# A change to a kernel

A Trainium2 kernel in raw Bass. Each change is traced through the code before it is run; then its result is given, and at the end why.

## The inputs

From the reference program:

~~~python
kernel_name = 'mk_prb_d1_jaxref_r4_3e92ba'
~~~

The reference program's inputs, by name, type and shape:

~~~text
L0_attn_u: float32 [16, 1024, 256]
L0_attn_in_proj_w: float32 [1156, 256]
L0_attn_conv_w: float32 [640, 4]
L0_attn_conv_b: float32 [640]
L0_attn_dt_bias: float32 [4]
L0_attn_A_log: float32 [4]
L0_attn_D: float32 [4]
L0_attn_x_norm_w: float32 [256]
L0_attn_x_norm_b: float32 [256]
L0_attn_rms_w: float32 [512]
L0_attn_out_proj_w: float32 [256, 512]
L0_ffn_w_gate: float32 [704, 256]
L0_ffn_w_up: float32 [704, 256]
L0_ffn_w_down: float32 [256, 704]
~~~

## The kernel

This version passes the check below. Parts that the changes do not touch are left out, as marked.

~~~python
from contextlib import ExitStack
import concourse.bass as bass
from concourse import mybir
F32 = mybir.dt.float32
U32 = mybir.dt.uint32
ALU = mybir.AluOpType
ACT = mybir.ActivationFunctionType
AX = mybir.AxisListType
P = 128
TILES = 4
BLOCK = P * TILES
HALVES = 2
TAPS = 4
FP4 = 16
EPS = 1e-5
ROUND = 1.5 * 2.0 ** 22
EXPONENT = 0x7F800000
JUST_BELOW = 1.0 - 2.0 ** -24
SIXTH = 1.0 / 6.0
class Place:
    def __init__(self, seq, off):
        self.seq, self.off = seq, off
    def count(self, per, extra):
        return self.seq * (HALVES * per) + (self.off * per + extra)
    def plus(self, n):
        return Place(self.seq, self.off + n)
class Signal:
    def __init__(self, sem, per, unit=1):
        self.sem, self.per, self.unit = sem, per, unit
        self.credit = per * unit
    def at(self, place, n=None):
        n = self.per - 1 if n is None else n
        return self.sem, place.count(self.per * self.unit, (self.per + n + 1) * self.unit)
# ... lines 34 to 43 left out
        self.before = list(self.per)
# ... lines 45 to 50 left out
    def of(self, *name):
        return self.slot[name][0]
    def filled(self, place, *name):
        b, i = self.slot[name]
        return self.filled_sem[b], place.count(self.per[b], self.before[b] + i + 1)
    def emptied(self, place, *name):
        b, i = self.slot[name]
        signal, ahead, n = self.read_by[self.order[b][i - 1]]
        return signal.at(place.plus(ahead - (i == 0)), n)
    def setup_filled(self, n):
        b, i = self.setup[n]
        return self.filled_sem[b], i + 1
def build(nc, u, in_proj_w, conv_w, conv_b, dt_bias, A_log, D_skip, x_norm_w, x_norm_b, rms_w,
          out_proj_w, w_gate, w_up, w_down, out):
    SEQS, LEN, DIM = u.shape
    INNER = out_proj_w.shape[1]
    HEADS = A_log.shape[0]
    FF = w_gate.shape[0]
    CONV = conv_w.shape[0]
    STATE = (CONV - INNER) // 2
    KT = DIM // P
    ZT = INNER // P
    XT = CONV // P
    assert LEN == HALVES * BLOCK and INNER == HEADS * P and HEADS == ZT and 2 * STATE == P
    MT = ZT + XT + 1
    DT0 = INNER + CONV
    FT = -(-FF // P)
    FR = FF - (FT - 1) * P
    FH = FF // 2
    WB = DIM // FP4
    HB = FF // FP4
    u_rows = u.rearrange("s (f t p) d -> s f p t d", p=P, t=TILES)
    out_rows = out.rearrange("s (f t p) d -> s f p t d", p=P, t=TILES)
    with ExitStack() as ctx:
        def sb(name, shape, dt=F32):
            return ctx.enter_context(nc.sbuf_tensor(name, shape, dt))
        def sem(name):
            return ctx.enter_context(nc.semaphore(name))
# ... lines 89 to 94 left out
        after = sb("after", [P, P])
# ... lines 96 to 165 left out
        banks = [ctx.enter_context(nc.psum_tensor(f"bank{b}", [P, 512], F32)) for b in range(8)]
        jobs, turns = [], [0, 1, 2, 3, 4, 5, 6, 7]
        def job(*name):
            jobs.append((name, turns[0]))
            turns.append(turns.pop(0))
        def ffn_jobs(t):
            for j in range(2):
                job("gate", t, j)
                job("up", t, j)
# ... lines 175 to 219 left out
        scratch = xraw[:, :, :, :].rearrange("p a m i -> p (a m i)")
        assert a_end <= 4 * part and max(a_end - a_gate, MT * DIM) <= HALVES * XT * (TAPS - 1 + BLOCK)
        moves = []
        for k in range(KT):
# ... lines 224 to 243 left out
        def signal(name, per, unit=1):
            return Signal(sem(name), per, unit)
# ... lines 246 to 341 left out
        def blocks(eng, body):
            with eng.Fori(0, SEQS - 1) as seq:
                for half_ in range(HALVES):
                    body(Place(seq, half_), half_, True)
            for half_ in range(HALVES):
                body(Place(SEQS - 1, half_), half_, half_ < HALVES - 1)
# ... lines 348 to 350 left out
        def _(sp):
# ... lines 352 to 362 left out
            sp.dma_start(raw_out, out_proj_w.rearrange("(m p) d -> p m d", p=P)).then_inc(weights_in, 16)
            def body(at, h, more):
                if more:
                    nxt = at.plus(1)
                    sp.wait_ge(*out_done.at(at.plus(-1)))
                    sp.sem_inc(waited, 1)
# ... lines 369 to 382 left out
        def _(pe):
# ... lines 384 to 400 left out
            def turn(at, name, source, ready):
                for k in range(KT):
                    pe.wait_ge(*ready.at(at))
                    pe.wait_ge(*bank.emptied(at.plus(-1), "next", name, k))
                    for t in range(TILES):
                        mm = nc.tensor.transpose(banks[bank.of("next", name, k)][:, t * P:(t + 1) * P],
                                                 source[:, t, k * P:(k + 1) * P], ident[:, :])
                    mm.then_inc(bank.filled_sem[bank.of("next", name, k)], 1)
            def in_proj(at, name, col, m):
                b = bank.of(name, m)
                pe.wait_ge(*bank.emptied(at, name, m))
                for k in range(KT):
                    mm = nc.tensor.matmul(banks[b][:, :], win_t[:, k, col:col + P], u2t[:, k, :],
                                          start=(k == 0), stop=(k == KT - 1))
                mm.then_inc(bank.filled_sem[b], 1)
            def ffn_up(at, t):
                for j in range(2):
                    for name, c0 in (("gate", j * FH), ("up", FF + j * FH)):
                        b = bank.of(name, t, j)
                        pe.wait_ge(*bank.emptied(at, name, t, j))
                        for k in range(KT):
                            mm = nc.tensor.matmul(banks[b][:, 0:FH], xqt[:, k, t * P:(t + 1) * P],
                                                  wgu_t[:, k, c0:c0 + FH], start=(k == 0), stop=(k == KT - 1))
                        mm.then_inc(bank.filled_sem[b], 1)
            xv3 = xv[:, :].rearrange("p (t d) -> p t d", t=TILES)
            turn(start, "u", u2n, u2n_done)
            turn(start, "q", xv3, xq_done)
            def body(at, h, more):
                pe.wait_ge(*u2t_done.at(at))
                pe.wait_ge(*bank.emptied(at, "dt"))
# ... lines 431 to 465 left out
                def scan_out(t):
                    first = h == 0 and t == 0
                    b = bank.of("y", t)
                    pe.wait_ge(*xdt_done.at(at, t))
# ... lines 470 to 488 left out
                def h_turn(t):
                    pe.wait_ge(*hq_done.at(at, t))
                    for part_, ks in ((0, range(0, 4)), (1, range(4, FT))):
                        b = bank.of("ht", t, part_)
                        pe.wait_ge(*bank.emptied(at, "ht", t, part_))
                        for q, k in enumerate(ks):
                            w = P if k < FT - 1 else FR
                            mm = nc.tensor.transpose(banks[b][0:w, q * P:(q + 1) * P],
                                                     hv[:, t % 2, k * P:k * P + w], ident[:, :])
                        mm.then_inc(bank.filled_sem[b], 1)
                def output(t):
                    b = bank.of("sumsq", t)
                    pe.wait_ge(*gsq_done.at(at, t))
                    pe.wait_ge(*bank.emptied(at, "sumsq", t))
                    for m in range(ZT):
                        mm = nc.tensor.matmul(banks[b][:, 0:1], gsq[:, t % 2, m], ones[:, 0:1],
                                              start=(m == 0), stop=(m == ZT - 1))
                    mm.then_inc(bank.filled_sem[b], 1)
                    b = bank.of("out", t)
                    pe.wait_ge(*bank.emptied(at, "out", t))
                    for m in range(ZT):
                        nc.tensor.matmul(banks[b][:, 0:DIM], g[:, t % 2, m], wout_t[:, m, :],
                                         start=(m == 0), stop=(m == ZT - 1))
                    pe.wait_ge(*ht_done.at(at, 2 * t + 1))
                    for k in range(FT):
                        w = P if k < FT - 1 else FR
                        mm = nc.tensor.matmul(banks[b][:, DIM:2 * DIM], ht[0:w, t % 2, k, :], wdown_t[0:w, k, :],
                                              start=(k == 0), stop=(k == FT - 1))
                    mm.then_inc(bank.filled_sem[b], 1)
                scan_in(0)
                for t in range(TILES):
                    if t < TILES - 1:
                        ffn_up(at, t + 1)
                    if t == TILES - 2 and more:
                        turn(at.plus(1), "u", u2n, u2n_done)
                    if t == TILES - 1 and more:
                        turn(at.plus(1), "q", xv3, xq_done)
                    if t < TILES - 1:
                        scan_in(t + 1)
                    scan_out(t)
                    if t:
                        output(t - 1)
                    h_turn(t)
                output(TILES - 1)
            blocks(pe, body)
        @blk.scalar
        def _(act):
            for s in (xc_round, u2t_done, xqt_done, dte_done, dtl_done, xraw_done, tap3_done, decay_done, carry_done, zs_done,
                      xc_done, xd_done, sg_done, hc_done, ht_done, gsq_done):
                act.sem_inc(s.sem, s.credit)
            for dst, src in ((xw_bc, x_norm_w), (xb_bc, x_norm_b), (rw_bc, rms_w), (d_bc, D_skip), (a_bc, A_log)):
                act.dma_start(dst[:, :], src.unsqueeze(0).broadcast_to((P, src.shape[0]))).then_inc(params_in, 16)
            act.dma_start(cw[:, :, :], conv_w.rearrange("(m p) j -> p m j", p=P)).then_inc(params_in, 16)
            act.dma_start(cb[:, :], conv_b.rearrange("(m p) -> p m", p=P),
                          allow_slow_non_contiguous=True).then_inc(params_in, 16)
            act.dma_start(dtb4[:, :], dt_bias.unsqueeze(1)).then_inc(params_in, 16)
            act.wait_ge(params_in, 8 * 16)
            act.activation(a_bc[:, :], a_bc[:, :], ACT.Exp).then_inc(a_exp, 1)
            for n, (srcs, width, rows, dst) in enumerate(moves):
                if n % 2:
                    act.wait_ge(*bank.setup_filled(n))
                    act.activation(dst, banks[bank.setup[n][0]][0:rows, 0:width], ACT.Copy).then_inc(moved[1], 1)
            def turned(at, name, dst, done, guard):
                for k in range(KT):
                    b = bank.of("next", name, k)
                    act.wait_ge(*bank.filled(at.plus(-1), "next", name, k))
                    if guard is not None:
                        act.wait_ge(*guard)
                    act.activation(dst[:, k, :], banks[b][:, :], ACT.Copy).then_inc(done.sem, 1)
            def x_round(at):
                act.wait_ge(*xe_done.at(at))
                act.activation(xe[:, :], xe[:, :], ACT.Relu, bias=round_bias[:, 0:1], scale=ROUND).then_inc(xc_round.sem, 1)
            def gates(at, t):
                for j in range(2):
                    b = bank.of("gate", t, j)
                    act.wait_ge(*bank.filled(at, "gate", t, j))
                    act.wait_ge(*(h_done.at(at, 2 * t - 2 + j) if t else h_done.at(at.plus(-1), 2 * TILES - 2 + j)))
                    act.activation(sg[:, j * FH:(j + 1) * FH], banks[b][:, 0:FH], ACT.Silu).then_inc(sg_done.sem, 1)
            act.wait_ge(consts_done, 4)
            x_round(start)
            turned(start, "u", u2t, u2t_done, None)
            turned(start, "q", xqt, xqt_done, None)
            def h_round(at, t):
                act.wait_ge(*he_done.at(at, t))
                act.activation(he[:, t % 2], he[:, t % 2], ACT.Relu, bias=round_bias[:, 0:1], scale=ROUND).then_inc(hc_done.sem, 1)
            def body(at, h, more):
                if h:
                    act.wait_ge(*xraw_done.at(at.plus(-1)))
                    act.wait_ge(*tap_done.at(at.plus(-1)))
                    act.activation(xraw[:, 1, :, 0:TAPS - 1], xraw[:, 0, :, BLOCK:], ACT.Copy).then_inc(halo_done, 1)
                for n, m in enumerate(x_order):
                    b = bank.of("x", m)
                    act.wait_ge(*bank.filled(at, "x", m))
                    if n == 0:
                        act.wait_ge(*tap_done.at(at.plus(-1)))
                        act.wait_ge(*bank.filled(at.plus(-1), "score", TILES - 1))
                        act.wait_ge(*c_moved.at(at.plus(-1)))
                        act.wait_ge(*xd_done.at(at.plus(-1)))
                    act.activation(xraw[:, h, m, TAPS - 1:], banks[b][:, :], ACT.Identity,
                                   bias=bias[:, ZT + m:ZT + m + 1]).then_inc(xraw_done.sem, 1)
                    act.activation(xc[:, m, :], banks[b][:, :], ACT.Identity, bias=bias_tap[:, m:m + 1],
                                   scale=cw[:, m, TAPS - 1:TAPS]).then_inc(tap3_done.sem, 1)
                    if n == 0:
                        act.wait_ge(*minus_abs_done.at(at))
                        act.activation(dte[:, :], dtn[:, :], ACT.Exp).then_inc(dte_done.sem, 1)
                    if n == 1:
                        act.wait_ge(*one_plus_done.at(at))
                        act.activation(dtl[:, :], dtw[:, :], ACT.Ln).then_inc(dtl_done.sem, 1)
                for t in range(TILES):
                    b = bank.of("seg", t)
                    act.wait_ge(*bank.filled(at, "seg", t))
                    if t == 0:
                        act.wait_ge(*att_done.at(at.plus(-1)))
                        act.wait_ge(*bw_done.at(at.plus(-1)))
                        act.wait_ge(*ce_done.at(at.plus(-1)))
                        act.wait_ge(*kept_done.at(at.plus(-1)))
                    act.activation(decay[:, t].rearrange("p h i -> p (h i)"), banks[b][:, :], ACT.Exp).then_inc(decay_done.sem, 1)
                    b = bank.of("cum", t)
                    act.wait_ge(*bank.filled(at, "cum", t))
                    act.activation(carry[:, t].rearrange("p h i -> p (h i)"), banks[b][0:STATE, :], ACT.Exp).then_inc(carry_done.sem, 1)
                for n, m in enumerate(x_order):
                    act.wait_ge(*tap_done.at(at, (TAPS - 1) * (n + 1) - 1))
                    act.activation(xc[:, m, :], xc[:, m, :], ACT.Silu).then_inc(xc_done.sem, 1)
                gates(at, 0)
                for m in range(ZT):
                    if m == 0:
                        act.wait_ge(*yd_done.at(at.plus(-1)))
                    act.wait_ge(*xc_done.at(at, m + 1))
                    act.activation(xd[:, m, :], xc[:, m, :], ACT.Copy, scale=d_bc[:, m:m + 1]).then_inc(xd_done.sem, 1)
                for m in range(ZT):
                    b = bank.of("z", m)
                    act.wait_ge(*bank.filled(at, "z", m))
                    if m == 0:
                        act.wait_ge(*g_done.at(at.plus(-1)))
                    act.activation(zs[:, m, :], banks[b][:, :], ACT.Silu, bias=bias[:, m:m + 1]).then_inc(zs_done.sem, 1)
                    if m == 1:
                        h_round(at, 0)
                def square(t):
                    act.wait_ge(*g_done.at(at, t))
                    if t < 2:
                        act.wait_ge(*bank.filled(at.plus(-1), "sumsq", TILES - 2 + t))
                    else:
                        act.wait_ge(*bank.filled(at, "sumsq", t - 2))
                    act.activation(gsq[:, t % 2], g[:, t % 2], ACT.Square).then_inc(gsq_done.sem, 1)
                for t in range(TILES):
                    if t < TILES - 1:
                        gates(at, t + 1)
                    if t == 0 and more:
                        x_round(at.plus(1))
                    if t == TILES - 2 and more:
                        turned(at.plus(1), "u", u2t, u2t_done, bank.filled(at, "z", ZT - 1))
                    if t == TILES - 1 and more:
                        turned(at.plus(1), "q", xqt, xqt_done, bank.filled(at, "up", TILES - 1, 1))
                    if t < TILES - 1:
                        h_round(at, t + 1)
                    square(t)
                    for part_, k0, k1, rows in ((0, 0, 4, P), (1, 4, FT - 1, P), (1, FT - 1, FT, FR)):
                        b = bank.of("ht", t, part_)
                        act.wait_ge(*bank.filled(at, "ht", t, part_))
                        if t < 2:
                            act.wait_ge(*bank.filled(at.plus(-1), "out", TILES - 2 + t))
                        else:
                            act.wait_ge(*bank.filled(at, "out", t - 2))
                        c0 = (k0 - 4 * part_) * P
                        ins = act.activation(ht[0:rows, t % 2, k0:k1].rearrange("p k i -> p (k i)"),
                                             banks[b][0:rows, c0:c0 + (k1 - k0) * P], ACT.Copy)
                        if k1 != FT - 1:
                            ins.then_inc(ht_done.sem, 1)
            blocks(act, body)
        @blk.gpsimd
        def _(pool):
            for s in (rstd1_done, rstd2_done, xv_done, xq_done, da_done, da_upto_done, att_done, ce_done,
                      kept_done, hq_done, hv_done, rg_done):
                pool.sem_inc(s.sem, s.credit)
            pool.memset(raw_in[:, MT - 1], 0.0)
            pool.memset(raw_gate[:, FT - 1], 0.0)
            pool.memset(raw_up[:, FT - 1], 0.0).then_inc(zeros_done, 1)
            pool.memset(minus_half[:, :], -0.5)
            pool.memset(half[:, :], 0.5)
            pool.memset(ident[:, :], 0.0)
            pool.memset(upto[:, :], 1.0)
            pool.memset(after[:, :], 1.0)
            pool.memset(round_bias[:, :], -ROUND)
            pool.memset(ones[:, :], 1.0).then_inc(consts_done, 1)
            pool.wait_ge(consts_done, 1)
            pool.affine_select(out=ident[:, :], in_=ident[:, :], compare_op=ALU.not_equal, fill=1.0, base=0,
                               pattern=[[-1, P]], channel_multiplier=1).then_inc(consts_done, 1)
            pool.affine_select(out=upto[:, :], in_=upto[:, :], compare_op=ALU.is_ge, fill=0.0, base=0,
                               pattern=[[1, P]], channel_multiplier=-1).then_inc(consts_done, 1)
            pool.affine_select(out=after[:, :], in_=after[:, :], compare_op=ALU.is_ge, fill=0.0, base=-1,
                               pattern=[[-1, P]], channel_multiplier=1).then_inc(consts_done, 1)
            pool.wait_ge(norm_in, 1)
            pool.tensor_tensor(nsq[:, :], nsq[:, :], half[:, :], ALU.pow).then_inc(norm_root, 1)
            def roots(at):
                pool.wait_ge(*mv_done.at(at))
                pool.tensor_tensor(rstd1[:, :], ve[:, :], minus_half[:, 0:TILES], ALU.pow).then_inc(rstd1_done.sem, 1)
                pool.wait_ge(*var2_done.at(at))
                pool.tensor_tensor(rstd2[:, :], ve2[:, :], minus_half[:, 0:TILES], ALU.pow).then_inc(rstd2_done.sem, 1)
            def spread(x, n):
                return x.unsqueeze(2).broadcast_to((P, n, FP4))
            def x_over_scale(at):
                pool.wait_ge(*xscale_done.at(at))
                pool.wait_ge(*bank.filled(at.plus(-2), "next", "q", KT - 1))
                pool.tensor_tensor(xv[:, :].rearrange("p (b e) -> p b e", e=FP4),
                                   xn[:, :, :].rearrange("p t (b e) -> p (t b) e", e=FP4),
                                   spread(xrs[:, :], TILES * WB), ALU.mult).then_inc(xv_done.sem, 1)
            def x_times_scale(at):
                pool.wait_ge(*xround_done.at(at))
                v = xv[:, :].rearrange("p (b e) -> p b e", e=FP4)
                pool.tensor_tensor(v, v, spread(xs[:, :], TILES * WB), ALU.mult).then_inc(xq_done.sem, 1)
            roots(start)
            pool.wait_ge(*xscale_done.at(start))
            pool.tensor_tensor(xv[:, :].rearrange("p (b e) -> p b e", e=FP4),
                               xn[:, :, :].rearrange("p t (b e) -> p (t b) e", e=FP4),
                               spread(xrs[:, :], TILES * WB), ALU.mult).then_inc(xv_done.sem, 1)
            x_times_scale(start)
            def h_over_scale(at, t):
                pool.wait_ge(*hscale_done.at(at, t))
                v = hv[:, t % 2].rearrange("p (b e) -> p b e", e=FP4)
                pool.tensor_tensor(v, v, spread(hrs[:, t % 2], HB), ALU.mult).then_inc(hv_done.sem, 1)
            def h_times_scale(at, t):
                pool.wait_ge(*hround_done.at(at, t))
                v = hv[:, t % 2].rearrange("p (b e) -> p b e", e=FP4)
                pool.tensor_tensor(v, v, spread(hs[:, t % 2], HB), ALU.mult).then_inc(hq_done.sem, 1)
            def rms_root(at, t):
                pool.wait_ge(*rq_done.at(at, t))
                pool.tensor_tensor(rg[:, t % 2:t % 2 + 1], rq[:, t % 2:t % 2 + 1], minus_half[:, 0:1],
                                   ALU.pow).then_inc(rg_done.sem, 1)
            def body(at, h, more):
                pool.wait_ge(*dt_done.at(at))
                pool.tensor_tensor(da[:, :, :], dts[:, :, :], a_bc[:, :].unsqueeze(1).broadcast_to((P, TILES, HEADS)),
                                   ALU.mult).then_inc(da_done.sem, 1)
                pool.wait_ge(*da_done.at(at))
                for t in range(TILES):
                    if t == 0:
                        pool.wait_ge(*bank.filled(at.plus(-1), "cum", TILES - 1))
                    pool.tensor_tensor(da_upto[:, t], upto[:, :].unsqueeze(1).broadcast_to((P, HEADS, P)),
                                       da[:, t].unsqueeze(2).broadcast_to((P, HEADS, P)), ALU.mult).then_inc(da_upto_done.sem, 1)
                if more:
                    roots(at.plus(1))
                h_over_scale(at, 0)
                for t in range(TILES):
                    pool.wait_ge(*scm_done.at(at, t))
                    pool.wait_ge(*decay_done.at(at, t))
                    if t < 2:
                        pool.wait_ge(*bank.filled(at.plus(-1), "state", TILES - 2 + t))
                    else:
                        pool.wait_ge(*bank.filled(at, "state", t - 2))
                    pool.tensor_tensor(att[:, t % 2], decay[:, t], scm[:, t % 2].unsqueeze(1).broadcast_to((P, HEADS, P)),
                                       ALU.mult).then_inc(att_done.sem, 1)
                    pool.wait_ge(*carry_done.at(at, t))
                    pool.wait_ge(*c_moved.at(at))
                    pool.tensor_tensor(ce[:, t % 2], carry[:, t],
                                       ct[:, t * P:(t + 1) * P].unsqueeze(1).broadcast_to((STATE, HEADS, P)),
                                       ALU.mult).then_inc(ce_done.sem, 1)
                    if t == 0 and more:
                        x_over_scale(at.plus(1))
                    h_times_scale(at, t)
                    if h or t:
                        pool.wait_ge(*state_done.at(*((at, t - 1) if t else (at.plus(-1), TILES - 1))))
                        pool.tensor_tensor(kept[:, :, :], state[:, t % 2],
                                           carry[:, t, :, P - 1:P].broadcast_to((STATE, HEADS, P)),
                                           ALU.mult).then_inc(kept_done.sem, 1)
                    else:
                        pool.sem_inc(kept_done.sem, 1)
                    if t > 1:
                        rms_root(at, t - 2)
                    if t < TILES - 1:
                        h_over_scale(at, t + 1)
                    if t == 1 and more:
                        x_times_scale(at.plus(1))
                rms_root(at, TILES - 2)
                rms_root(at, TILES - 1)
            blocks(pool, body)
        @blk.vector
        def _(dve):
            for s in (stats_done, mv_done, var2_done, rstd12_done, xn_done, u2n_done, xamax_done, xs_done, xrs_done,
                      xscale_done, xe_done, xt_done, xround_done, dtr_done, minus_abs_done, one_plus_done, lost_done, dt_rest_done, dt_done, tap_done, h_done, hamax_done, hs_done, hrs_done,
                      hscale_done, he_done, htm_done, hround_done, xdt_done, scm_done, bw_done, rq_done, mix_done,
                      out_done, yd_done, g_done, state_done):
                dve.sem_inc(s.sem, s.credit)
            chain = [0]
            def link(ins):
                chain[0] += 1
                ins.then_inc(setup_dve, 1)
                dve.wait_ge(setup_dve, chain[0])
            dve.wait_ge(weights_in, 8 * 16)
            link(dve.memset(nsq[:, 0:1], 0.0))
            link(dve.tensor_tensor(scratch[:, 0:MT * DIM], arena[:, a_in:a_out], arena[:, a_in:a_out], ALU.mult))
            link(dve.tensor_reduce(nsq[:, 0:MT], scratch[:, 0:MT * DIM].rearrange("p (m d) -> p m d", m=MT), AX.X, ALU.add))
            link(dve.tensor_tensor(scratch[:, 0:2 * INNER], arena[:, a_out:a_gate], arena[:, a_out:a_gate], ALU.mult))
            dve.tensor_reduce(nsq[:, MT:MT + 2], scratch[:, 0:2 * INNER].rearrange("p (m d) -> p m d", m=2), AX.X,
                              ALU.add).then_inc(norm_in, 1)
            q3 = raw_q.rearrange("p (b e) -> p b e", e=FP4)
            nb = (a_end - a_gate) // FP4
            link(dve.tensor_reduce(wamax[:, :], q3, AX.X, ALU.max, apply_absolute_value=True))
            link(dve.tensor_scalar(wamax[:, :], wamax[:, :], SIXTH, 1e-12, ALU.mult, ALU.max))
            link(dve.reciprocal(wrs[:, :], wamax[:, :]))
            link(dve.tensor_scalar(wrs[:, :], wrs[:, :], JUST_BELOW, None, ALU.mult))
            link(dve.tensor_tensor(q3, q3, wrs[:, :].unsqueeze(2).broadcast_to((P, nb, FP4)), ALU.mult))
            grain = scratch[:, 0:a_end - a_gate]
            link(dve.tensor_scalar(grain.bitcast(U32), raw_q.bitcast(U32), EXPONENT, None, ALU.bitwise_and))
            link(dve.tensor_scalar(grain, grain, 1.0, ROUND, ALU.max, ALU.mult))
            link(dve.tensor_tensor(raw_q, raw_q, grain, ALU.add))
            link(dve.tensor_tensor(raw_q, raw_q, grain, ALU.subtract))
            link(dve.tensor_tensor(q3, q3, wamax[:, :].unsqueeze(2).broadcast_to((P, nb, FP4)), ALU.mult))
            dve.sem_inc(raw_ready, 1)
            dve.wait_ge(norm_root, 1)
            dve.wait_ge(params_in, 8 * 16)
            link(dve.tensor_scalar(nsq[:, :], nsq[:, :], 1e-6, None, ALU.max))
            link(dve.reciprocal(nsq[:, :], nsq[:, :]))
            link(dve.tensor_scalar(nsq[:, 0:MT], nsq[:, 0:MT], float(DIM) ** -0.5, None, ALU.mult))
            link(dve.tensor_tensor(raw_in, raw_in, nsq[:, 0:MT].unsqueeze(2).broadcast_to((P, MT, DIM)), ALU.mult))
            sc3 = scratch[:, 0:MT * DIM].rearrange("p (m d) -> p m d", m=MT)
            link(dve.tensor_tensor(sc3, raw_in, xb_bc[:, :].unsqueeze(1).broadcast_to((P, MT, DIM)), ALU.mult))
            link(dve.tensor_reduce(bias[:, :], sc3, AX.X, ALU.add))
            link(dve.tensor_tensor(raw_in, raw_in, xw_bc[:, :].unsqueeze(1).broadcast_to((P, MT, DIM)), ALU.mult))
            dve.sem_inc(raw_ready, 1)
            link(dve.tensor_tensor(raw_out, raw_out, nsq[:, MT:MT + 2].unsqueeze(2).broadcast_to((P, 2, INNER)), ALU.mult))
            link(dve.tensor_tensor(raw_out, raw_out, rw_bc[:, :].unsqueeze(1).broadcast_to((P, 2, INNER)), ALU.mult))
            dve.sem_inc(raw_ready, 1)
            link(dve.memset(xraw[:, 0, :, 0:TAPS - 1], 0.0))
            tap3 = cw[:, :, TAPS - 1]
            link(dve.tensor_tensor(bias_tap[:, :], bias[:, ZT:ZT + XT], tap3, ALU.mult))
            link(dve.tensor_tensor(bias_tap[:, :], bias_tap[:, :], cb[:, :], ALU.add))
            link(dve.tensor_tensor(dtb4[:, :], dtb4[:, :], bias[0:HEADS, MT - 1:MT], ALU.add))
            dve.wait_ge(consts_done, 4)
            link(dve.tensor_scalar(diag4[:, :], ident[0:HEADS, 0:HEADS], dtb4[:, 0:1], None, ALU.mult))
            dve.sem_inc(raw_ready, 1)
            dve.wait_ge(a_exp, 1)
            link(dve.tensor_scalar(a_bc[:, :], a_bc[:, :], -1.0, None, ALU.mult))
            for n, (srcs, width, rows, dst) in enumerate(moves):
                if n % 2 == 0:
                    dve.wait_ge(*bank.setup_filled(n))
                    dve.tensor_copy(dst, banks[bank.setup[n][0]][0:rows, 0:width]).then_inc(moved[0], 1)
            dve.wait_ge(*bank.setup_filled(len(moves)))
            b = bank.setup[len(moves)][0]
            dve.tensor_copy(dtb_bc[:, :], banks[b][:, 0:HEADS]).then_inc(moved[0], 1)
            def norm_stats(at, h):
                dve.wait_ge(*loaded.at(at))
                for t in range(TILES):
                    dve.bn_stats(stats[:, t], u_in[:, h, t]).then_inc(stats_done.sem, 1)
                dve.wait_ge(*stats_done.at(at))
                dve.sem_inc(waited, 1)
                for t in range(TILES):
                    mm = dve.bn_aggr(mv[:, t], stats[:, t])
                mm.then_inc(rstd12_done.sem, 1)
                dve.wait_ge(*rstd12_done.at(at, 0))
                dve.tensor_scalar(ve[:, :], mv[:, :, 1], EPS, None, ALU.add).then_inc(mv_done.sem, 1)
            def norm_second(at):
                dve.wait_ge(*rstd1_done.at(at))
                dve.tensor_tensor(ve2[:, :], mv[:, :, 1], rstd1[:, :], ALU.mult).then_inc(xt_done.sem, 1)
                dve.wait_ge(*xt_done.at(at, 0))
                dve.tensor_tensor(ve2[:, :], ve2[:, :], rstd1[:, :], ALU.mult).then_inc(xt_done.sem, 1)
                dve.wait_ge(*xt_done.at(at, 1))
                dve.tensor_scalar(ve2[:, :], ve2[:, :], EPS, None, ALU.add).then_inc(var2_done.sem, 1)
            def norm_apply(at, h):
                dve.wait_ge(*xv_done.at(at.plus(-1)))
                for t in range(TILES):
                    ins = dve.tensor_scalar(xn[:, t], u_in[:, h, t], mv[:, t, 0:1], rstd1[:, t:t + 1], ALU.subtract, ALU.mult)
                ins.then_inc(xn_done.sem, 1)
                dve.wait_ge(*rstd2_done.at(at))
                dve.wait_ge(*xn_done.at(at))
                for t in range(TILES):
                    if t == 0 and h is not None:
                        pass
                    ins = dve.tensor_scalar(u2n[:, t], xn[:, t], rstd2[:, t:t + 1], None, ALU.mult)
                ins.then_inc(u2n_done.sem, 1)
            def x_scales(at):
                dve.tensor_reduce(xs[:, :], xn[:, :, :].rearrange("p t (b e) -> p (t b) e", e=FP4), AX.X, ALU.max,
                                  apply_absolute_value=True).then_inc(xamax_done.sem, 1)
                dve.wait_ge(*xamax_done.at(at))
                dve.tensor_scalar(xs[:, :], xs[:, :], SIXTH, 1e-12, ALU.mult, ALU.max).then_inc(xs_done.sem, 1)
                dve.wait_ge(*xs_done.at(at))
                dve.reciprocal(xrs[:, :], xs[:, :]).then_inc(xrs_done.sem, 1)
                dve.wait_ge(*xrs_done.at(at))
                dve.tensor_scalar(xrs[:, :], xrs[:, :], JUST_BELOW, None, ALU.mult).then_inc(xscale_done.sem, 1)
            def x_exponent(at):
                dve.wait_ge(*xv_done.at(at))
                dve.tensor_scalar(xe[:, :].bitcast(U32), xv[:, :].bitcast(U32), EXPONENT, None,
                                  ALU.bitwise_and).then_inc(xe_done.sem, 1)
            def x_to_grid(at):
                dve.wait_ge(*xc_round.at(at))
                dve.scalar_tensor_tensor(out=xv[:, :], in0=xe[:, :], scalar=ROUND, in1=xv[:, :], op0=ALU.add,
                                         op1=ALU.add).then_inc(xt_done.sem, 1)
                dve.wait_ge(*xt_done.at(at, 2))
                dve.scalar_tensor_tensor(out=xv[:, :], in0=xe[:, :], scalar=ROUND, in1=xv[:, :], op0=ALU.add,
                                         op1=ALU.subtract, reverse1=True).then_inc(xround_done.sem, 1)
            norm_stats(start, 0)
            norm_second(start)
            norm_apply(start, 0)
            x_scales(start)
            x_exponent(start)
            x_to_grid(start)
            def h_make(at, t):
                for j in range(2):
                    b = bank.of("up", t, j)
                    dve.wait_ge(*bank.filled(at, "up", t, j))
                    dve.wait_ge(*sg_done.at(at, 2 * t + j))
                    if j == 0:
                        if t < 2:
                            dve.wait_ge(*bank.filled(at.plus(-1), "ht", TILES - 2 + t, 1))
                        else:
                            dve.wait_ge(*bank.filled(at, "ht", t - 2, 1))
                    dve.tensor_tensor(hv[:, t % 2, j * FH:(j + 1) * FH], sg[:, j * FH:(j + 1) * FH], banks[b][:, 0:FH],
                                      ALU.mult).then_inc(h_done.sem, 1)
                dve.wait_ge(*h_done.at(at, 2 * t + 1))
                dve.tensor_reduce(hs[:, t % 2], hv[:, t % 2].rearrange("p (b e) -> p b e", e=FP4), AX.X, ALU.max,
                                  apply_absolute_value=True).then_inc(hamax_done.sem, 1)
                dve.wait_ge(*hamax_done.at(at, t))
                dve.tensor_scalar(hs[:, t % 2], hs[:, t % 2], SIXTH, 1e-12, ALU.mult, ALU.max).then_inc(hs_done.sem, 1)
                dve.wait_ge(*hs_done.at(at, t))
                dve.reciprocal(hrs[:, t % 2], hs[:, t % 2]).then_inc(hrs_done.sem, 1)
                dve.wait_ge(*hrs_done.at(at, t))
                dve.tensor_scalar(hrs[:, t % 2], hrs[:, t % 2], JUST_BELOW, None, ALU.mult).then_inc(hscale_done.sem, 1)
            def h_exponent(at, t):
                dve.wait_ge(*hv_done.at(at, t))
                dve.tensor_scalar(he[:, t % 2].bitcast(U32), hv[:, t % 2].bitcast(U32), EXPONENT, None,
                                  ALU.bitwise_and).then_inc(he_done.sem, 1)
            def h_to_grid(at, t):
                dve.wait_ge(*hc_done.at(at, t))
                dve.scalar_tensor_tensor(out=hv[:, t % 2], in0=he[:, t % 2], scalar=ROUND, in1=hv[:, t % 2], op0=ALU.add,
                                         op1=ALU.add).then_inc(htm_done.sem, 1)
                dve.wait_ge(*htm_done.at(at, t))
                dve.scalar_tensor_tensor(out=hv[:, t % 2], in0=he[:, t % 2], scalar=ROUND, in1=hv[:, t % 2], op0=ALU.add,
                                         op1=ALU.subtract, reverse1=True).then_inc(hround_done.sem, 1)
            def body(at, h, more):
                nxt = at.plus(1)
                dve.wait_ge(*bank.filled(at, "dt"))
                dve.tensor_tensor(dtr[:, :].rearrange("p (t h) -> p t h", t=TILES),
                                  banks[bank.of("dt")][:, 0:TILES * HEADS].rearrange("p (t h) -> p t h", t=TILES),
                                  dtb_bc[:, :].unsqueeze(1).broadcast_to((P, TILES, HEADS)), ALU.add).then_inc(dtr_done.sem, 1)
                dve.wait_ge(*dtr_done.at(at))
                dve.scalar_tensor_tensor(out=dtn[:, :], in0=dtr[:, :], scalar=-1.0, in1=dtr[:, :], op0=ALU.mult,
                                         op1=ALU.min).then_inc(minus_abs_done.sem, 1)
                dve.wait_ge(*dte_done.at(at))
                dve.tensor_scalar(dtw[:, :], dte[:, :], 1.0, None, ALU.add).then_inc(one_plus_done.sem, 1)
                dve.wait_ge(*one_plus_done.at(at))
                dve.scalar_tensor_tensor(out=dtn[:, :], in0=dtw[:, :], scalar=-1.0, in1=dte[:, :], op0=ALU.add,
                                         op1=ALU.subtract).then_inc(lost_done.sem, 1)
                dve.wait_ge(*lost_done.at(at))
                dve.scalar_tensor_tensor(out=dtr[:, :], in0=dtr[:, :], scalar=0.0, in1=dtn[:, :], op0=ALU.max,
                                         op1=ALU.subtract).then_inc(dt_rest_done.sem, 1)
                dve.wait_ge(*dt_rest_done.at(at))
                dve.wait_ge(*dtl_done.at(at))
                dve.wait_ge(*da_done.at(at.plus(-1)))
                dve.tensor_tensor(dts[:, :, :].rearrange("p t h -> p (t h)"), dtr[:, :], dtl[:, :], ALU.add).then_inc(dt_done.sem, 1)
                if h:
                    dve.wait_ge(halo_done, at.seq + 1)
                for n, m in enumerate(x_order):
                    dve.wait_ge(*xraw_done.at(at, n))
                    dve.wait_ge(*tap3_done.at(at, n))
                    for j in range(TAPS - 1):
                        dve.scalar_tensor_tensor(out=xc[:, m, :], in0=xraw[:, h, m, j:j + BLOCK], scalar=cw[:, m, j:j + 1],
                                                 in1=xc[:, m, :], op0=ALU.mult, op1=ALU.add).then_inc(tap_done.sem, 1)
                        dve.wait_ge(*tap_done.at(at, (TAPS - 1) * n + j))
                if more:
                    norm_stats(nxt, (h + 1) % 2)
                    norm_second(nxt)
                    dve.wait_ge(*bank.filled(at.plus(-1), "next", "u", KT - 1))
                    norm_apply(nxt, (h + 1) % 2)
                h_make(at, 0)
                if more:
                    x_scales(nxt)
                def scan_operands(t):
                    b = bank.of("xtok", t)
                    dve.wait_ge(*bank.filled(at, "xtok", t))
                    if t < 2:
                        dve.wait_ge(*bank.filled(at.plus(-1), "state", TILES - 2 + t))
                    else:
                        dve.wait_ge(*bank.filled(at, "state", t - 2))
                    dve.tensor_tensor(xdt[:, t % 2], banks[b][:, :].rearrange("p (h i) -> p h i", h=HEADS),
                                      dts[:, t].unsqueeze(2).broadcast_to((P, HEADS, P)), ALU.mult).then_inc(xdt_done.sem, 1)
                    b2 = bank.of("score", t)
                    dve.wait_ge(*bank.filled(at, "score", t))
                    dve.tensor_tensor(scm[:, t % 2], banks[b2][:, P:2 * P], upto[:, :], ALU.mult).then_inc(scm_done.sem, 1)
                    dve.wait_ge(*decay_done.at(at, t))
                    dve.tensor_tensor(bw[:, t % 2], banks[b2][:, 0:STATE].unsqueeze(1).broadcast_to((P, HEADS, STATE)),
                                      decay[:, t, :, P - 1:P].broadcast_to((P, HEADS, STATE)), ALU.mult).then_inc(bw_done.sem, 1)
                scan_operands(0)
                h_exponent(at, 0)
                h_to_grid(at, 0)
                if more:
                    x_exponent(nxt)
                for t in range(TILES):
                    if t < TILES - 1:
                        h_make(at, t + 1)
                        scan_operands(t + 1)
                        h_exponent(at, t + 1)
                    if t == 0 and more:
                        x_to_grid(nxt)
                    b = bank.of("y", t)
                    dve.wait_ge(*bank.filled(at, "y", t))
                    dve.wait_ge(*xd_done.at(at))
                    dve.wait_ge(*zs_done.at(at))
                    if t < 2:
                        dve.wait_ge(*bank.filled(at.plus(-1), "out", TILES - 2 + t))
                        dve.wait_ge(*gsq_done.at(at.plus(-1), TILES - 2 + t))
                    else:
                        dve.wait_ge(*bank.filled(at, "out", t - 2))
                        dve.wait_ge(*gsq_done.at(at, t - 2))
                    dve.tensor_tensor(g[:, t % 2], banks[b][:, :].rearrange("p (h i) -> p h i", h=HEADS),
                                      xd[:, :, t * P:(t + 1) * P], ALU.add).then_inc(yd_done.sem, 1)
                    dve.wait_ge(*yd_done.at(at, t))
                    dve.tensor_tensor(g[:, t % 2], g[:, t % 2], zs[:, :, t * P:(t + 1) * P], ALU.mult).then_inc(g_done.sem, 1)
                    if t < TILES - 1:
                        h_to_grid(at, t + 1)
                    b = bank.of("state", t)
                    dve.wait_ge(*bank.filled(at, "state", t))
                    psum = banks[b][0:STATE, :].rearrange("p (h i) -> p h i", h=HEADS)
                    dve.wait_ge(*kept_done.at(at, t))
                    if h == 0 and t == 0:
                        dve.tensor_copy(state[:, (t + 1) % 2], psum).then_inc(state_done.sem, 1)
                    else:
                        dve.tensor_tensor(state[:, (t + 1) % 2], psum, kept[:, :, :], ALU.add).then_inc(state_done.sem, 1)
                    if t:
                        self_rms(dve, at, t - 1)
                        output(at, h, t - 1)
                self_rms(dve, at, TILES - 1)
                output(at, h, TILES - 1)
            def self_rms(dve, at, t):
                b = bank.of("sumsq", t)
                dve.wait_ge(*bank.filled(at, "sumsq", t))
                dve.tensor_scalar(rq[:, t % 2:t % 2 + 1], banks[b][:, 0:1], 1.0 / INNER, EPS, ALU.mult,
                                  ALU.add).then_inc(rq_done.sem, 1)
            def output(at, h, t):
                b = bank.of("out", t)
                dve.wait_ge(*bank.filled(at, "out", t))
                dve.wait_ge(*rg_done.at(at, t))
                if t == 0:
                    dve.wait_ge(*stored.at(at.plus(-1)))
                dve.scalar_tensor_tensor(out=o_sb[:, h, t], in0=banks[b][:, 0:DIM], scalar=rg[:, t % 2:t % 2 + 1],
                                         in1=u_in[:, h, t], op0=ALU.mult, op1=ALU.add).then_inc(mix_done.sem, 1)
                dve.wait_ge(*mix_done.at(at, t))
                dve.tensor_tensor(o_sb[:, h, t], o_sb[:, h, t], banks[b][:, DIM:2 * DIM], ALU.add).then_inc(out_done.sem, 1)
            blocks(dve, body)
_INS = ["u", "in_proj_w", "conv_w", "conv_b", "dt_bias", "A_log", "D", "x_norm_w", "x_norm_b", "rms_w", "out_proj_w"]
_NAMES = ["L0_attn_" + n for n in _INS] + ["L0_ffn_w_gate", "L0_ffn_w_up", "L0_ffn_w_down"]
def kernel(**inputs):
    import numpy as _np
    import concourse.bacc as _bacc
    from concourse import mybir as _mybir
    from concourse.bass_utils import run_bass_kernel_spmd as _run
    nc = _bacc.Bacc("TRN2", target_bir_lowering=False, num_devices=1)
    arrays, args = {}, []
    for name in _NAMES:
        a = _np.ascontiguousarray(inputs[name])
        arrays[f"in_{name}"] = a
        args.append(nc.dram_tensor(f"in_{name}", a.shape, _mybir.dt.from_np(a.dtype), kind="ExternalInput").ap())
    shape = inputs["L0_attn_u"].shape
    args.append(nc.dram_tensor("out_0", shape, _mybir.dt.from_np(_np.dtype("float32")), kind="ExternalOutput").ap())
    build(nc, *args)
    r = _run(nc, [arrays], core_ids=[0])
    return r.results[0]["out_0"]
~~~

## The check

Each version is built for the chip and then run in the instruction-level simulator with its race detector on. The run must end, and the outputs must be finite and agree with the reference within bounds. A version can fail by a data race, a semaphore race, a deadlock, NaN or inf, wrong values, a read of memory that it has not written, or a refusal by the build. The simulator fills memory that was never written with NaN and refuses most reads of bytes that still belong to an earlier tile.

## Change 1, to the kernel above

~~~diff
--- before.py
+++ after.py
@@ -621,8 +621,7 @@
                     if m == 0:
                         act.wait_ge(*g_done.at(at.plus(-1)))
                     act.activation(zs[:, m, :], banks[b][:, :], ACT.Silu, bias=bias[:, m:m + 1]).then_inc(zs_done.sem, 1)
-                    if m == 1:
-                        h_round(at, 0)
+                h_round(at, 0)
                 def square(t):
                     act.wait_ge(*g_done.at(at, t))
                     if t < 2:
@@ -743,7 +742,6 @@
                                        ALU.mult).then_inc(ce_done.sem, 1)
                     if t == 0 and more:
                         x_over_scale(at.plus(1))
-                    h_times_scale(at, t)
                     if h or t:
                         pool.wait_ge(*state_done.at(*((at, t - 1) if t else (at.plus(-1), TILES - 1))))
                         pool.tensor_tensor(kept[:, :, :], state[:, t % 2],
@@ -753,9 +751,10 @@
                         pool.sem_inc(kept_done.sem, 1)
                     if t > 1:
                         rms_root(at, t - 2)
+                    h_times_scale(at, t)
                     if t < TILES - 1:
                         h_over_scale(at, t + 1)
-                    if t == 1 and more:
+                    if t == 2 and more:
                         x_times_scale(at.plus(1))
                 rms_root(at, TILES - 2)
                 rms_root(at, TILES - 1)
@@ -974,9 +973,6 @@
                     if t < TILES - 1:
                         h_make(at, t + 1)
                         scan_operands(t + 1)
-                        h_exponent(at, t + 1)
-                    if t == 0 and more:
-                        x_to_grid(nxt)
                     b = bank.of("y", t)
                     dve.wait_ge(*bank.filled(at, "y", t))
                     dve.wait_ge(*xd_done.at(at))
@@ -991,8 +987,6 @@
                                       xd[:, :, t * P:(t + 1) * P], ALU.add).then_inc(yd_done.sem, 1)
                     dve.wait_ge(*yd_done.at(at, t))
                     dve.tensor_tensor(g[:, t % 2], g[:, t % 2], zs[:, :, t * P:(t + 1) * P], ALU.mult).then_inc(g_done.sem, 1)
-                    if t < TILES - 1:
-                        h_to_grid(at, t + 1)
                     b = bank.of("state", t)
                     dve.wait_ge(*bank.filled(at, "state", t))
                     psum = banks[b][0:STATE, :].rearrange("p (h i) -> p h i", h=HEADS)
@@ -1001,9 +995,15 @@
                         dve.tensor_copy(state[:, (t + 1) % 2], psum).then_inc(state_done.sem, 1)
                     else:
                         dve.tensor_tensor(state[:, (t + 1) % 2], psum, kept[:, :, :], ALU.add).then_inc(state_done.sem, 1)
+                    if t < TILES - 1:
+                        h_exponent(at, t + 1)
                     if t:
                         self_rms(dve, at, t - 1)
                         output(at, h, t - 1)
+                    if t < TILES - 1:
+                        h_to_grid(at, t + 1)
+                    if t == 1 and more:
+                        x_to_grid(nxt)
                 self_rms(dve, at, TILES - 1)
                 output(at, h, TILES - 1)
             def self_rms(dve, at, t):
~~~

### Trace

1. The hunks in order.
   - ACT: `h_round(at, 0)` moves from after z tile 1 to after all four z tiles (`he`, `hc_done`, z banks).
   - Pool: `h_times_scale(at, t)` moves below `kept` and `rms_root(t-2)` (`hv`, `hs`, `hq_done`).
   - Pool: `x_times_scale` moves from t=1 to t=2 (`xv`, `xs`, `xq_done`).
   - DVE: `h_exponent(t+1)` moves below the state update (`he`, `he_done`).
   - DVE: `h_to_grid(t+1)` moves below `output(t-1)` (`hv`, `htm_done`, `hround_done`).
   - DVE: `x_to_grid(nxt)` moves from t=0 to the end of t=1 (`xv`, `xt_done`, `xround_done`).
   No operand, shape or allocation changes. Each call keeps its own waits and increments, and the trips per block stay 4 for h and 1 for x.

2. ACT, h_round(0). It waits `he_done.at(at, 0)`, which DVE gives before its t loop, after `scan_operands(0)`. DVE then waits `hc_done` 0 in `h_to_grid(at, 0)`, so DVE now also waits for z tiles 2 and 3. Can those need DVE past that point? The PE lines issuing z are left out (partly left out body), and so is most of the bank order. ACT already had to pass all z tiles before `gates(at, 1)`, and DVE `h_make(1)` waits `sg_done` from it. No printed line puts z behind a later DVE result.

3. First trip, t=0. DVE runs h_make(1), scan_operands(1), g(0) and state(0). State(0) needs `kept_done` 0. Pool reaches kept(0) after att(0), ce(0) and x_over_scale, needing of DVE only what it gives before its t loop and the previous block's `state_done`. Pool then runs h_times_scale(0), which needs `hround_done` 0 from DVE before the loop, and h_over_scale(1), which needs hscale(1) from h_make(1). So hv_done(1) arrives, h_exponent(1) runs, ACT passes x_round (its xe came before the loop) and runs h_round(1), and h_to_grid(1) closes. PE needs only scan_out(0) for this, which precedes h_turn(0).

4. Trip t=1 is the suspicious one: DVE `output(0)` waits `rg_done` 0, produced by Pool at t=2, while Pool t=2 also holds x_times_scale, which waits for DVE's x_to_grid after output(0). Is this a ring? Pool t=1 needs hround(1), given at the end of DVE t=0, and hscale(2), given by h_make(2). Pool t=2 takes scm(2) from scan_operands(2) in DVE t=1, then kept(2), which needs state_done(1), issued before output(0), then rms_root(0), which needs rq(0). All precede `h_times_scale(at, 2)`. DVE output(0) proceeds, h_to_grid(2) gives hround(2), x_to_grid gives xround, and Pool finishes. The order rms_root before h_times_scale breaks the ring.

5. Trip t=2. h_exponent(3) needs Pool h_over_scale(3), after the step 4 work. State(2) needs PE scan_out(2), which follows turn u. ACT `turned` u comes before h_round(3), so it does not wait on DVE for that. Output(1) needs rms_root(1) in Pool t=3, after kept(3), which needs state_done(2), already given. Trip t=3: PE turn q waits xq_done, given in Pool t=2. Pool and DVE need nothing of PE t=3 to reach it. DVE t=3 has no h_make, and the final two rms_root calls are unchanged.

6. Banks: ht(t) is emptied by ACT after h_round(t+1), which now depends on state(t). PE issues scan_out(t) before h_turn(t), so no reuse of that bank can stand in front of its producer. Out(t-1) is emptied in the same DVE trip as before.

7. Races on `hs`, `hrs` and `hv`: h_make(t+1) overwrites the parity read by h_times_scale(t-1). It waits `bank.filled(at, "ht", t - 1, 1)`, and PE's h_turn(t-1) waited hq_done(t-1). For h_make(0) and h_make(1) the previous block's ht does it. On `he`: h_exponent(t+1) waits hv_done(t+1), behind Pool's wait on hround(t), later than hround(t-1). Covered.

8. Races on `xv`, `xs` and `xe`: the next block's x_scales writes `xs` after DVE waited dt filled. PE issued dt after turn q, which waited xq_done, so Pool's later read is finished. The next `xv` write waits q filled. The next x_exponent waits xv_done, behind x_times_scale's wait on xround.

9. Counts: `xt_done` gets indices 0 and 1 in norm_second, then 2 in x_to_grid, still in that order before the next norm_second. `htm_done`, `hc_done` and `hq_done` keep rising t order. Same-engine read-after-write keeps explicit waits (`mix_done`, `htm_done`, `xt_done`), matching the Trainium skill's VectorE page, which says the drain does not protect such reads.

10. Forecast: no fault found. The riskiest point is x_to_grid behind output(0) against Pool t=2, closed by `rms_root(at, t - 2)` standing before `h_times_scale(at, t)` and `x_times_scale`. The remaining doubt is the unseen z and bank order. A pass is expected.

Verdict before the run: it passes the check (chance of passing: 90 in 100).

### Result

The version passed the check.

## Why change 1 passed

A near version deadlocked:

~~~text
DeadlockException: Deadlock detected!
simulate(): machine quiescent with 14 timeline(s) still parked — deadlock:
  Core 0: PL waits for DVE, DVE waits for PL.
  The program has branches, so an instruction said to be still to come may never run.
  Core 0: PL is stuck at I-2774 (TensorTensor, kernel.py:697): xround_done (Sem135) is 2 and must be >= 3. DVE I-3572 (TensorScalarPtr, kernel.py:874) would add 1, but comes 7 instructions after I-3558, where DVE is stuck; 2 more instructions would add to it.
[cut]
~~~

From that version to this one:

~~~diff
--- before.py
+++ after.py
@@ -755,5 +755,5 @@
                     if t < TILES - 1:
                         h_over_scale(at, t + 1)
-                    if t == 1 and more:
+                    if t == 2 and more:
                         x_times_scale(at.plus(1))
                 rms_root(at, TILES - 2)
~~~

The move could most easily have closed a ring between Pool and DVE at `x_times_scale`. DVE now calls `x_to_grid(nxt)` at the end of trip t=1, after `output(at, h, t - 1)`, which for t=1 waits `rg_done.at(at, 0)`. Pool gives that value only in `rms_root(at, t - 2)` of its trip t=2. The line that keeps the order right is `if t == 2 and more:`, which places `x_times_scale(at.plus(1))` after that `rms_root`.

The near version has `if t == 1 and more:` there, and the diff between the two is that one line. Pool then waits `xround_done` at the end of its trip t=1, before it can reach `rms_root(at, 0)`. The message shows this: PL is stuck on the TensorTensor I-2774, with `xround_done` at 2 where 3 is needed, and the DVE instruction I-3572 that would add 1 comes 7 instructions after I-3558, where DVE is stuck. The cut message does not print DVE's own wait; from the code it is likely the `rg_done` wait in `output(at, h, 0)`. Each engine then waits for the other, whatever the timing. The rule comes from the code: each engine's waits are met in its program order.

The trace in hindsight. Step 4 decided it: it asked whether `output(0)`, `rms_root(0)` and `x_to_grid` form a ring, and put all of Pool's needs before the wait. Its closing words, "The order rms_root before h_times_scale breaks the ring", are incomplete: for the near version's ring the deciding placement is `x_times_scale` in trip t=2, which step 10 names as well. Step 5 says "Pool and DVE need nothing of PE t=3 to reach it"; recounted for `xq_done` in Pool t=2, this holds. Step 2 rested on the left-out part of PE's body, for the z order; that dt comes after turn q, as step 8 says, follows from the printed code, because turn q stands in the previous block's PE body and the `dt` wait opens the next one. The pass settles the z-order doubt and shows no race in the simulator; it settles nothing for the chip.

To carry over. When a producer call is moved later on one engine, past a wait on a second engine, check that the second engine's wait for that producer stands after the increment which the first engine now needs, counting the loop trip on both sides.
